# A change to a kernel

A Trainium2 kernel in raw Bass. Each change is traced through the code before it is run; then its result is given, and at the end why.

## The inputs

The reference program's inputs, by name, type and shape:

~~~text
L0_attn_x: float32 [8, 512, 256]
L0_attn_Wq: float32 [256, 256]
L0_attn_bq: float32 [256]
L0_attn_Wk: float32 [256, 256]
L0_attn_bk: float32 [256]
L0_attn_Wv: float32 [256, 256]
L0_attn_bv: float32 [256]
L0_attn_Wo: float32 [256, 256]
L0_attn_bo: float32 [256]
L0_ffn_expert_embeddings: float32 [8, 256]
L0_ffn_first_linear: float32 [8, 512, 256]
L0_ffn_second_linear: float32 [8, 256, 512]
L0_c: float32 [8, 256]
L0_wmod: float32 [256, 1536]
~~~

## The kernel

This version passes the check below. Parts that the changes do not touch are left out, as marked.

~~~python
from collections import namedtuple
from contextlib import ExitStack
import concourse.bass as bass
from concourse import mybir
F32 = mybir.dt.float32
F32R = mybir.dt.float32r
BF16 = mybir.dt.bfloat16
I32 = mybir.dt.int32
U32 = mybir.dt.uint32
ALU = mybir.AluOpType
ACT = mybir.ActivationFunctionType
AX = mybir.AxisListType
P = 128
BATCH, SEQ, D = 8, 512, 256
HEADS, HD = 16, 16
KH = D // P
TILES = SEQ // P
HPH = P // HD
ROWS32 = 32
GROUPS = P // ROWS32
TOKENS = BATCH * SEQ
EXPERTS, INTER = 8, 512
CAP = -(-TOKENS // EXPERTS)
SLOT_TILES = CAP // P
LISTS = EXPERTS * SLOT_TILES
IB = INTER // P
EPS = 1e-5
NO_SLOT = 2 * EXPERTS * CAP - 1
ROW_W, ROW_G = D, D + EXPERTS
ROW = 2 * D + EXPERTS
# ... lines 31 to 33 left out
def batch(h, p):
    return Batch(2 * h + p, h, p)
def is_last(b):
    return bool(b) and isinstance(b.n, int) and b.n == BATCH - 1
def full(ap):
    return ap.bitcast(F32)
def wait(eng, sem, value):
    if isinstance(value, int) and value <= 0:
        return
    eng.wait_ge(sem, value)
def steps(eng, step, tail):
    last = BATCH // 2
# ... lines 46 to 54 left out
def adaln_kernel(nc, x, wqT, wkT, wvT, woT, biases, bo, embT, w1T, w2T, cT, wmod, out):
    rows = nc.dram_tensor("token_rows", (TOKENS, ROW), F32, kind="Internal").ap()
# ... lines 57 to 62 left out
    row_tiles = rows.rearrange("(b t p) r -> b p t r", p=P, t=TILES)
    ctx = ExitStack()
    with ctx:
        def sb(name, shape, dt=F32):
            return ctx.enter_context(nc.sbuf_tensor(name, shape, dt))
        def sem(name):
            return ctx.enter_context(nc.semaphore(name))
# ... lines 70 to 76 left out
        ident = sb("ident", [P, P])
# ... lines 78 to 99 left out
        mod_all = [sb(f"mod_all{p}", [P, 3, D]) for p in range(2)]
# ... lines 101 to 125 left out
        top = sb("top", [P, TILES, 8])
        top_i = sb("top_i", [P, TILES, 8], U32)
        top_f = sb("top_f", [P, TILES, 2])
        gap = sb("gap", [P, TILES])
        e2 = sb("e2", [P, TILES])
# ... lines 131 to 136 stand in the diff
        carry = sb("carry", [P, EXPERTS], BF16)
        slot = sb("slot", [P, TILES, EXPERTS])
        chosen = sb("chosen", [P, 2, TILES, EXPERTS])
# ... lines 140 to 143 left out
        in_list = sb("in_list", [P, 2 * TILES, 3, LISTS], BF16)
# ... lines 145 to 150 left out
        def first(name, shape, dt=F32):
            return first_ctx.enter_context(nc.sbuf_tensor(name, shape, dt))
# ... lines 153 to 161 left out
        qT = [first(f"qT{p}", [P, KH, SEQ]) for p in range(2)]
        k_tok = [first(f"k_tok{p}", [P, TILES - 1, D]) for p in range(2)]
        den_sb = first("den_sb", [HEADS, SEQ])
        h1_hi, h1_lo = (first(f"h1_{part}", [P, KH, SEQ], F32R) for part in ("hi", "lo"))
        xhat = first("xhat", [P, TILES, D])
# ... lines 167 to 172 stand in the diff
            return [sb(f"{name}{q}", shape, dt) for q in range(2)]
        w1_sb, w2_sb = pair("w1_sb", [P, KH, INTER]), pair("w2_sb", [P, IB, D])
        w1_hi, w2_hi = pair("w1_hi", [P, KH, INTER], F32R), pair("w2_hi", [P, IB, D], F32R)
        w1_lo, w2_lo = pair("w1_lo", [P, KH, INTER], F32R), pair("w2_lo", [P, IB, D], F32R)
        xg = pair("xg", [P, SLOT_TILES, ROW])
        aside = pair("aside", [P, SLOT_TILES, EXPERTS + D])
        x_hi, x_lo = pair("x_hi", [P, KH, CAP], F32R), pair("x_lo", [P, KH, CAP], F32R)
        in_hi, in_lo = pair("in_hi", [P, IB, CAP], F32R), pair("in_lo", [P, IB, CAP], F32R)
# ... lines 181 to 188 left out
        two = [ctx.enter_context(nc.psum_tensor(f"bank{i}", [P, 512], F32)) for i in range(2)]
        quad = ctx.enter_context(nc.psum_tensor("quad", [P, GROUPS, 512], F32))
        last2 = [ctx.enter_context(nc.psum_tensor(f"bank{i}", [P, 512], F32)) for i in (6, 7)]
        bank = two + [quad[:, r, :] for r in range(GROUPS)] + last2
# ... lines 193 to 203 stand in the diff
            return ring[0] if is_last(b) else o_bank
        def in_tail(b):
            return isinstance(b.n, int) and b.n >= BATCH - 2
        FH_ORDER, Q_ORDER, K_ORDER, SUM_ORDER = (1, 0), (1, 0), (0, 1), (0, 1)
        V_ORDER, KT_ORDER, RH_ORDER = (0, 1), (0, 1), (0, 1)
        H_BANK, Q_BANK, K_BANK = (ring[1], ring[0]), (ring[1], ring[0]), (ring[1], ring[0])
        V_BANK, KT_BANK, RH_BANK = (ring[1], ring[1]), (ring[0], ring[0]), (ring[0], ring[1])
        DEN_BANK, LOGIT_BANK, COUNT_BANK, LIST_BANK = ring[0], ring[1], ring[0], ring[1]
# ... lines 212 to 221 left out
        names = """
# ... lines 223 to 228 left out
            stats2 mean2 rstd2_on xhat_on h2_on rh_mm lg_mm count_mm list_mm h2T_on logits_on top_on topi_on
            gap_on e2_on small oh_on carry_on sum_on slot_on slots_on lists_on row_on
            tok_on gT_mm x_hi_on x_lo_on m1_mm in_hi_on in_lo_on aside_on w_hi_on w_lo_on w_ld m2_mm y_on scat
        """.split()
# ... lines 233 to 238 stand in the diff
        wmod_in = [sem(f"wmod_in{j}") for j in range(3)]
        x_in = [sem(f"x_in{p}") for p in range(2)]
        ga_in = [sem(f"ga_in{p}") for p in range(2)]
        mod_in = [sem(f"mod_in{p}") for p in range(2)]
        x1_out = [sem(f"x1_out{p}") for p in range(2)]
        rows_out = sem("rows_out")
        w1_in = [sem(f"w1_in{q}") for q in range(2)]
        w2_in = [sem(f"w2_in{q}") for q in range(2)]
        gathered = [[sem(f"gathered{q}_{t}") for t in range(SLOT_TILES)] for q in range(2)]
        SMALL = 18
        held = [0]
        def hold(eng, sem, value):
            wait(eng, sem, value)
            if not isinstance(value, int):
                cell = spare[:, held[0]:held[0] + 1]
                held[0] += 1
                if eng is nc.gpsimd:
                    eng.tensor_tensor(cell, neg_half[:, 0:1], neg_half[:, 0:1], ALU.add)
                else:
                    eng.memset(cell, 0.0)
        block = ctx.enter_context(nc.Block())
        def loads_of(e, q):
# ... lines 261 to 266 stand in the diff
        def _(sp):
            def load_wmod(j):
                sp.dma_start(wmod_sb[j][:, :, :],
# ... lines 270 to 288 left out
            def load_mod(b):
                wait(sp, rows_out, 32 * (b.n - 1))
                sp.dma_start(mod_all[b.p][:, :, :].rearrange("p m d -> p (m d)"),
                             mod_dram[b.n, SB * D:MODS * D].partition_broadcast(P))\
                    .then_inc(mod_in[b.p], 16)
# ... lines 294 to 334 left out
            def step(early, front, attend, route):
# ... lines 336 to 354 left out
                if route:
                    sp.wait_ge(S["row_on"], 2 * (route.n + 1))
# ... lines 357 to 361 left out
            def rows_h(b):
                sp.dma_start(row_tiles[b.n, :, :, 0:ROW_G], h2[:, :, :]).then_inc(rows_out, 16)
            def rows_gate(b):
                sp.dma_start(row_tiles[b.n, :, :, ROW_G:ROW],
                             mod_all[b.p][:, 2, :].unsqueeze(1).to_broadcast([P, TILES, D])).then_inc(rows_out, 16)
            def tail(a, r):
# ... lines 368 to 370 left out
                wait(sp, S["sc_on"], TILES * 2 * BATCH)
                load_expert(0, 0)
                load_expert(1, 1)
                sp.wait_ge(mod_in[a.p], 16 * (a.h + 1))
                rows_gate_end(a)
                sp.wait_ge(S["row_on"], 2 * (r.n + 1))
                rows_h(r)
# ... lines 378 to 385 stand in the diff
            steps(sp, step, tail)
            with sp.Fori(1, EXPERTS // 2) as i:
                load_expert(2 * i, 0)
                load_expert(2 * i + 1, 1)
            wait(sp, S["scat"], 16 * LISTS)
            for p in range(2):
                wait(sp, x1_out[p], 16 * BATCH // 2)
        @block.gpsimd
        def _(gp):
            gp.memset(ident[:, :], 0.0).then_inc(S["ident_on"], 1)
# ... lines 396 to 452 left out
            def gate_weights(b):
                wait(gp, S["wo_mm"], TILES * b.n)
                for k in range(KH):
                    gp.tensor_tensor(wog[:, k, :], wo_sb[:, k, :], ga_all[b.p][:, :], ALU.mult)\
                        .then_inc(S["wog_on"], 1)
            def norm2(b):
                hold(gp, S["mean2"], TILES * (b.n + 1))
                hold(gp, S["xhat_on"], TILES * b.n)
                gp.tensor_scalar(var2[:, :], mv2[:, :, 1], EPS, None, ALU.add).then_inc(S["rstd2_on"], 1)
                gp.tensor_scalar(negm2[:, :], mv2[:, :, 0], -1.0, None, ALU.mult).then_inc(S["rstd2_on"], 1)
# ... lines 463 to 465 left out
                gp.tensor_tensor(shift2[:, :], negm2[:, :], rstd2[:, :], ALU.mult).then_inc(S["rstd2_on"], 1)
            def row_h(b, xhat):
                gp.wait_ge(mod_in[b.p], 16 * (b.h + 1))
                wait(gp, rows_out, 32 * b.n)
                gp.wait_ge(S["xhat_on"], TILES * (b.n + 1))
                shape = [P, TILES, D]
                gp.tensor_tensor(h2[:, :, 0:D], xhat[:, :, :],
                                 mod_all[b.p][:, 1, :].unsqueeze(1).to_broadcast(shape), ALU.mult)\
                    .then_inc(S["h2_on"], 1)
                gp.wait_ge(S["h2_on"], b.n + 1)
                gp.tensor_tensor(h2[:, :, 0:D], h2[:, :, 0:D],
                                 mod_all[b.p][:, 0, :].unsqueeze(1).to_broadcast(shape), ALU.add)\
                    .then_inc(S["row_on"], 1)
# ... lines 479 to 493 left out
            def norm2_tiles(b, at, before):
                hold(gp, S["mean2"], TILES * b.n + at.stop)
                hold(gp, S["xhat_on"], TILES * b.n)
                gp.tensor_scalar(var2[:, at], mv2[:, at, 1], EPS, None, ALU.add).then_inc(S["rstd2_on"], 1)
                gp.tensor_scalar(negm2[:, at], mv2[:, at, 0], -1.0, None, ALU.mult).then_inc(S["rstd2_on"], 1)
                gp.wait_ge(S["rstd2_on"], before + 2)
# ... lines 500 to 513 stand in the diff
                wait(gp, S["gT_mm"], KH * (e - 1))
                wait(gp, S["aside_on"], e - 1)
                for t in range(SLOT_TILES):
                    at = SLOT_TILES * e + t
                    gp.indirect_dma_start(
                        out=xg[q][:, t, :], out_offset=None, in_=rows,
                        in_offset=bass.IndirectOffsetOnAxis(ap=tok_i[:, 0, at:at + 1], axis=0),
                        bounds_check=TOKENS - 1, oob_is_err=False).then_inc(gathered[q][t], 16)
            def scatter(e):
                q = e % 2
                wait(gp, S["scat"], 16 * SLOT_TILES * e)
                for t in range(SLOT_TILES):
                    at = SLOT_TILES * e + t
                    gp.wait_ge(S["y_on"], SLOT_TILES * e + t + 1)
                    gp.indirect_dma_start(
                        out=out_rows,
                        out_offset=bass.IndirectOffsetOnAxis(ap=tok_i[:, 1, at:at + 1], axis=0),
                        in_=y_sb[q][:, t, :], in_offset=None,
# ... lines 532 to 538 stand in the diff
            gather(0)
            gather(1)
            for e in range(2, EXPERTS):
# ... lines 542 to 546 left out
        def _(act):
# ... lines 548 to 555 left out
            def modulate_h(to, done, b, k):
                act.activation(to[:, k, :], H_BANK[k][:, :], ACT.Identity,
                               bias=mod_T[:, 0, k, bass.ds(b.n, 1)],
                               scale=mod_T[:, 1, k, bass.ds(b.n, 1)]).then_inc(S[done], 1)
# ... lines 560 to 563 left out
            def split_weights():
                act.wait_ge(S["w_in"], 16 * 4)
                for j in range(3):
                    act.activation(wqkv_hi[:, j, :, :], wqkv_sb[j], ACT.Copy).then_inc(S["qkv_hi_on"], 1)
            def exp_min(w, out, k, source, done, count):
                act.activation(out[:, k, :], source[:, :], ACT.Relu, bias=neg_b[:, w, k:k + 1],
                               scale=-1.0).then_inc(S[done], 1)
                act.wait_ge(S[done], count + 1)
                act.activation(out[:, k, :], out[:, k, :], ACT.Exp, scale=-1.0).then_inc(S[done], 1)
            def exp_q(b, k):
                done = KH * b.n + Q_ORDER.index(k)
                act.wait_ge(S["q_mm"], done + 1)
                exp_min(0, q_exp, k, q_bank(b, k), "q_expd", 2 * done)
            def exp_k(b, k):
                done = KH * b.n + K_ORDER.index(k)
# ... lines 579 to 681 left out
            def widen_rden():
                wait(act, rden_tok_on, 1)
                act.activation(rden_wide[:, :, :].rearrange("p t (h d) -> p t h d", d=HD),
                               rden_tok[:, :, :].unsqueeze(3).to_broadcast([P, TILES, HEADS, HD]), ACT.Copy)                    .then_inc(rden_wide_on, 1)
            def rden_rows_of(b):
                for k in range(KH):
                    act.wait_ge(rden_turned, k + 1)
                    act.activation(rden[b.p][:, k, :], ring[k][:, :], ACT.Copy).then_inc(rden_all, 1)
# ... lines 690 to 695 left out
            def tail(a, r):
# ... lines 697 to 706 left out
                x1_tiles(a, xhat_end, range(TILES - 1, TILES))
# ... lines 708 to 710 left out
            def turn_rows(e, q):
                for k in range(KH):
                    act.wait_ge(S["gT_mm"], KH * e + k + 1)
                    act.activation(x_hi[q][:, k, :], bank[k][:, :], ACT.Copy)\
# ... lines 715 to 720 stand in the diff
                act.activation(w1_hi[q][:, :, :], w1_sb[q][:, :, :], ACT.Copy).then_inc(S["w_hi_on"], 1)
                wait(act, w2_in[q], loads_of(e, q))
                act.activation(w2_hi[q][:, :, :], w2_sb[q][:, :, :], ACT.Copy).then_inc(S["w_hi_on"], 1)
            def relu(e, q):
                for i in range(IB):
                    act.wait_ge(S["m1_mm"], IB * e + i + 1)
                    act.activation(in_hi[q][:, i, :], bank[2 + i][:, :], ACT.Relu)\
                        .then_inc(S["in_hi_on"], 1)
            def next_expert(e, q):
                relu(e, q)
# ... lines 731 to 737 stand in the diff
                next_expert(2 * i, 0)
                next_expert(2 * i + 1, 1)
            next_expert(EXPERTS - 2, 0)
            relu(EXPERTS - 1, 1)
        @block.tensor
        def _(pe):
# ... lines 744 to 758 left out
            def project_biases():
# ... lines 760 to 763 left out
                mm(bank[7][:, 0:D], ones[0:1, 0:P], bo_row[:, :], start=False, stop=True).then_inc(S["bo_mm"], 1)
# ... lines 765 to 841 left out
            def turn_rden(b):
                wait(pe, S["k_tok_on"], 2 * BATCH)
                wait(pe, S["v_on"], 4 * BATCH)
                wait(pe, S["lists_on"], BATCH - 2)
                wait(pe, rden_wide_on, 1)
                for k in range(KH):
                    for t in range(TILES):
                        last = nc.tensor.transpose(ring[k][:, tok(t)], rden_wide[:, t, k * P:(k + 1) * P],
                                                   ident[:, :])
                    last.then_inc(rden_turned, 1)
            def scores(b, t):
# ... lines 853 to 857 left out
                for k in range(KH):
                    for r in range(GROUPS):
                        if k == 0 and r % 2 == 0:
                            wait(pe, S["masked"], 2 * (TILES * b.n + t) - 1 + r // 2)
                        at = slice(ROWS32 * r, ROWS32 * (r + 1))
# ... lines 863 to 866 left out
            def numerator(b, t):
# ... lines 868 to 885 left out
            def heads_of(b, t, k):
                for h in range(HPH):
                    head = k * HPH + h
                    at = 32 * (h // 2)
# ... lines 890 to 895 left out
            def update_state(b, t):
                if t == 0:
                    if is_first(b):
                        wait(pe, S["modT_on"], 2)
                    pe.wait_ge(S["k_tok_on"], 2 * (b.n + 1))
                    pe.wait_ge(S["v_on"], 4 * (b.n + 1))
                wait(pe, S["state_on"], (TILES - 1) * b.n + t)
                for k in range(KH):
                    last = mm(kv_bank[:, k * P:(k + 1) * P].rearrange("p (a b c) -> p a b c", b=2, c=HD),
                              k_tok[b.p][:, t, k * P:(k + 1) * P],
                              v_pad[b.p][:, t, k * HPH // 2:(k + 1) * HPH // 2, 0:4:3, :],
                              start=(t == 0 and k == 0), stop=(t == TILES - 2), skip_group_check=True)
                last.then_inc(S["kv_mm"], 1)
            def out_project(b, t):
                pe.wait_ge(S["oT_on"], TILES * b.n + t + 1)
                pe.wait_ge(S["wog_on"], KH * (b.n + 1))
                if is_last(b):
                    wait(pe, S["x1_on"], TILES * b.n + t)
                    wait(pe, rden_all, KH)
                for k in range(KH):
                    last = mm(x1_bank(b)[:, 0:D], oT[t % 2][:, k, :], wog[:, k, :], start=(k == 0),
                              stop=(k == KH - 1))
                last.then_inc(S["wo_mm"], 1)
# ... lines 919 to 924 left out
            def turn_tile(b, t):
                if t == 0:
                    wait(pe, S["masked"], 2 * TILES * BATCH)
                pe.wait_ge(S["xhat_on"], TILES * b.n + t + 1)
                for k in range(KH):
                    last = nc.tensor.transpose(quad[:, t, tok(k)], xhat_end[:, t, k * P:(k + 1) * P], ident[:, :])
                last.then_inc(S["rh_mm"], 1)
            def logits_tile(b, t):
                pe.wait_ge(S["h2T_on"], KH * b.n + KH * (t + 1))
                for k in range(KH):
                    last = mm(END_LOGITS[:, t * EXPERTS:(t + 1) * EXPERTS], h2T_end[:, k, tok(t)],
                              emb_sb[:, k, :], start=(k == 0), stop=(k == KH - 1))
                if t == TILES - 1:
                    last.then_inc(S["lg_mm"], 1)
# ... lines 939 to 945 left out
            def route_counts(b):
# ... lines 947 to 951 left out
                for t in range(TILES - 1):
                    mm(count_bank(b)[:, (t + 1) * EXPERTS:n].rearrange("p (t e) -> p t e", e=EXPERTS), ones_bf[:, :],
                       both_bf[:, t:t + 1, :].to_broadcast([P, TILES - 1 - t, EXPERTS]), start=False, stop=False,
                       skip_group_check=True)
                mm(count_bank(b)[:, 0:n].rearrange("p (t e) -> p t e", e=EXPERTS), ones_bf[:, :],
                   carry[:, :].unsqueeze(1).to_broadcast([P, TILES, EXPERTS]),
                   start=False, stop=True, skip_group_check=True).then_inc(S["count_mm"], 1)
            def route_lists(b):
# ... lines 960 to 967 stand in the diff
                    first_step(front)
                    return
                if front and isinstance(front.n, int) and front.n == 1:
                    pe.wait_ge(S["v_on"], 4)
                    pe.wait_ge(S["k_tok_on"], 2)
                if attend:
                    scores(attend, 0)
                if front:
                    wait(pe, S["k_tok_on"], 2 * front.n)
                    front_h(front, 1)
                    if route:
                        wait(pe, S["lists_on"], route.n)
# ... lines 980 to 1048 left out
                if front:
                    pe.wait_ge(S["v_on"], 4 * front.n + 2)
                    front_v(front, 1)
                    if route:
                        pe.wait_ge(S["slot_on"], route.n + 1)
                    else:
                        if is_last(front):
                            wait(pe, rden_tok_on, 1)
                        else:
                            pe.wait_ge(S["den_on"], front.n + 1)
# ... lines 1059 to 1100 stand in the diff
            def product(out, a, b, first, last):
                (a_hi, a_lo), (b_hi, b_lo) = a, b
                mm(out, a_hi, b_hi, start=first, stop=False)
                mm(out, a_lo, b_hi, start=False, stop=False)
                return mm(out, a_hi, b_lo, start=False, stop=last)
            def turn_rows(e, q):
                wait(pe, S["x_lo_on"], KH * e)
                for t in range(SLOT_TILES):
                    wait(pe, gathered[q][t], loads_of(e, q))
                    for k in range(KH):
                        last = nc.tensor.transpose(bank[k][:, tok(t)], xg[q][:, t, k * P:(k + 1) * P],
                                                   ident[:, :])
                        if t == SLOT_TILES - 1:
                            last.then_inc(S["gT_mm"], 1)
            def up(e, q):
                pe.wait_ge(S["x_lo_on"], KH * (e + 1))
                pe.wait_ge(S["w_lo_on"], 2 * e + 1)
                for i in range(IB):
                    wait(pe, S["in_lo_on"], IB * (e - 1) + i + 1)
                    cols = slice(i * P, (i + 1) * P)
                    for k in range(KH):
                        last = product(bank[2 + i][:, :], (w1_hi[q][:, k, cols], w1_lo[q][:, k, cols]),
                                       (x_hi[q][:, k, :], x_lo[q][:, k, :]), k == 0, k == KH - 1)
                    last.then_inc(S["m1_mm"], 1)
            def down(e, q):
                pe.wait_ge(S["in_lo_on"], IB * (e + 1))
                pe.wait_ge(S["w_lo_on"], 2 * e + 2)
                for t in range(SLOT_TILES):
                    wait(pe, S["y_on"], SLOT_TILES * e + t - 1)
                    for i in range(IB):
# ... lines 1131 to 1139 stand in the diff
                up(2 * i - 1, 1)
                turn_rows(2 * i, 0)
                down(2 * i - 1, 1)
                up(2 * i, 0)
                turn_rows(2 * i + 1, 1)
                down(2 * i, 0)
            up(EXPERTS - 1, 1)
            down(EXPERTS - 1, 1)
        @block.vector
        def _(dve):
# ... lines 1150 to 1152 left out
            v.tensor_scalar(c_exp[:, :, :], c_exp[:, :, :], 1.0, None, ALU.add).then_inc(S["silu_on"], 1)
# ... lines 1154 to 1156 left out
            v.tensor_tensor(silu[:, :, :], c_sb[:, :, :], c_exp[:, :, :], ALU.mult).then_inc(S["silu_on"], 1)
# ... lines 1158 to 1165 left out
            v.tensor_reduce(odd_head[:, :], same_head[:, :].rearrange("p (g s d) -> p g s d", s=2, d=HD)[:, :, 1, 0],
                            AX.X, ALU.add).then_inc(S["of_on"], 1)
# ... lines 1168 to 1237 left out
            def q_max(b, k):
                done = KH * b.n + Q_ORDER.index(k)
# ... lines 1240 to 1260 left out
            def normalise(b, t):
                if t == 0:
                    if is_last(b):
                        wait(dve, rden_all, KH)
                    else:
                        dve.wait_ge(rden_in[b.p], 16 * HPH * (b.h + 1))
                dve.wait_ge(S["oT_mm"], TILES * b.n + t + 1)
                wait(dve, S["wo_mm"], TILES * b.n + t - 1)
                v.tensor_tensor(oT[t % 2][:, :, :], o_bank[:, 0:KH * P].rearrange("p (k i) -> p k i", k=KH),
                                rden[b.p][:, :, tok(t)], ALU.mult).then_inc(S["oT_on"], 1)
            def mask(b, t):
                if t == 0 and isinstance(b.n, int) and b.n == 0:
                    wait(dve, S["mod_out"], 16)
                wait(dve, S["oT_mm"], TILES * b.n + t - 1)
                for a in range(2):
                    dve.wait_ge(S["sc_on"], 2 * (TILES * b.n + t) + a + 1)
                    v.tensor_tensor(sT[t % 2][:, 8 * a:8 * (a + 1), :].rearrange("p (r s) i -> p r (s i)", s=2),
                                    quad[:, 2 * a:2 * a + 2, :].rearrange("p r (k c) -> p (r k) c", k=KH),
                                    causal[:, :, :].rearrange("p s i -> p (s i)").unsqueeze(1)
                                    .to_broadcast([P, 4, 2 * P]), ALU.mult).then_inc(S["masked"], 1)
# ... lines 1281 to 1287 left out
            def residual(b, t):
                if t == 0:
                    dve.wait_ge(S["xb_on"], b.n + 1)
                dve.wait_ge(S["wo_mm"], TILES * b.n + t + 1)
                v.tensor_tensor(x1[b.p][:, t, :], x1_bank(b)[:, 0:D], x1[b.p][:, t, :], ALU.add)\
                    .then_inc(S["x1_on"], 1)
                dve.wait_ge(S["x1_on"], TILES * b.n + t + 1)
                v.bn_stats(stat2[:, t, :], x1[b.p][:, t, :]).then_inc(S["stats2"], 1)
            def mean2_tile(b, t):
                hold(dve, S["stats2"], TILES * b.n + t + 1)
                v.bn_aggr(mv2[:, t, :], stat2[:, t, :]).then_inc(S["mean2"], 1)
            def mean2(b):
                hold(dve, S["stats2"], TILES * (b.n + 1))
                for t in range(TILES):
                    v.bn_aggr(mv2[:, t, :], stat2[:, t, :]).then_inc(S["mean2"], 1)
            def chain(b):
                done = [0]
                def mark(ins, sync=True):
                    ins.then_inc(S["small"], 1)
                    done[0] += 1
                    if sync:
                        wait(dve, S["small"], SMALL * b.n + done[0])
                return done, mark
            te = [P, TILES, EXPERTS]
            def keep_logits(b):
                dve.wait_ge(S["lg_mm"], b.n + 1)
                v.tensor_copy(logits[:, :, :],
                              logit_bank(b)[:, 0:TILES * EXPERTS].rearrange("p (t e) -> p t e", t=TILES))\
                    .then_inc(S["logits_on"], 1)
            def route_top(b):
                hold(dve, S["logits_on"], b.n + 1)
# ... lines 1319 to 1339 stand in the diff
                                            in0=w12[:, 1, :].unsqueeze(2).to_broadcast(te), scalar=0.0,
                                            in1=one_hot[:, 1, :, :], op0=ALU.is_gt, op1=ALU.mult))
                v.tensor_tensor(both_bf[:, :, :], one_hot[:, 0, :, :], one_hot[:, 1, :, :], ALU.add)\
# ... lines 1343 to 1348 stand in the diff
            def keep_carry(b):
                dve.wait_ge(S["oh_on"], b.n + 1)
                v.tensor_reduce(tiles_sum[:, :], both_bf[:, :, :].rearrange("p t e -> p e t"), AX.X, ALU.add)\
                    .then_inc(S["sum_on"], 1)
                dve.wait_ge(S["sum_on"], b.n + 1)
                dve.wait_ge(S["count_mm"], b.n + 1)
                v.tensor_tensor(carry[:, :], carry[:, :], tiles_sum[:, :], ALU.add).then_inc(S["carry_on"], 1)
            def route_slots(b, mark):
# ... lines 1357 to 1360 left out
                v.scalar_tensor_tensor(out=slot[:, :, :], in0=count, scalar=float(CAP), in1=slot[:, :, :],
                                       op0=ALU.is_le, op1=ALU.mult).then_inc(S["slot_on"], 1)
                dve.wait_ge(S["slot_on"], b.n + 1)
# ... lines 1364 to 1368 left out
            def route_places(b, mark):
# ... lines 1370 to 1373 left out
                shape = [P, 2 * TILES, LISTS]
# ... lines 1375 to 1388 left out
            def route_lists(b):
                dve.wait_ge(S["list_mm"], b.n + 1)
                v.tensor_tensor(lists[:, :, :], list_bank(b)[:, 0:3 * LISTS].rearrange("p (a l) -> p a l", a=3),
                                lists[:, :, :], ALU.add).then_inc(S["lists_on"], 1)
# ... lines 1393 to 1407 left out
            def step(early, front, attend, route):
# ... lines 1409 to 1453 left out
                if route:
                    done, mark = chain(route)
# ... lines 1456 to 1460 left out
                if route:
                    route_weights(route, mark)
                    route_slots(route, mark)
                if attend:
                    residual(attend, 2)
                if route:
# ... lines 1467 to 1515 stand in the diff
                .then_inc(S["tok_on"], 1)
            dve.wait_ge(S["tok_on"], 2)
            v.tensor_copy(tok_i[:, 0, :], tok_f[:, 0, :]).then_inc(S["tok_on"], 1)
            v.tensor_tensor(tok_i[:, 1, :], tok_f[:, 1, :], tok_f[:, 0, :], ALU.add).then_inc(S["tok_on"], 1)
            def weights_lo(e, q, w, raw, hi, lo):
                dve.wait_ge(S["w_hi_on"], 2 * e + w + 1)
                v.tensor_tensor(lo[q][:, :, :], raw[q][:, :, :], full(hi[q][:, :, :]), ALU.subtract)\
                    .then_inc(S["w_lo_on"], 1)
            def rows_lo(e, q):
                for k in range(KH):
                    dve.wait_ge(S["x_hi_on"], KH * e + k + 1)
                    v.tensor_tensor(x_lo[q][:, k, :], bank[k][:, :], full(x_hi[q][:, k, :]), ALU.subtract)\
                        .then_inc(S["x_lo_on"], 1)
            def relu_lo(e, q):
                for i in range(IB):
                    dve.wait_ge(S["in_hi_on"], IB * e + i + 1)
# ... lines 1532 to 1534 left out
            def weigh(e, q, tiles):
                for t in tiles:
                    if t == 0:
                        dve.wait_ge(S["aside_on"], e + 1)
# ... lines 1539 to 1541 left out
                        wait(dve, S["scat"], 16 * SLOT_TILES * (e - 1))
                    dve.wait_ge(S["m2_mm"], SLOT_TILES * e + t + 1)
                    v.scalar_tensor_tensor(out=y_sb[q][:, t, :], in0=bank[6 + t % 2][:, 0:D],
                                           scalar=w_now[q][:, t:t + 1], in1=aside[q][:, t, EXPERTS:],
                                           op0=ALU.mult, op1=ALU.mult).then_inc(S["y_on"], 1)
            def next_expert(e, q):
                relu_lo(e, q)
                rows_lo(e + 1, 1 - q)
                weigh(e, q, range(2))
                weights_lo(e + 1, 1 - q, 0, w1_sb, w1_hi, w1_lo)
                weigh(e, q, range(2, SLOT_TILES))
# ... lines 1553 to 1559 stand in the diff
            next_expert(1, 1)
            with dve.Fori(1, EXPERTS // 2 - 1) as i:
                next_expert(2 * i, 0)
# ... lines 1563 to 1565 left out
            weigh(EXPERTS - 1, 1, range(SLOT_TILES))
# ... lines 1567 to 1590 left out
~~~

## The check

Each version is built for the chip and then run in the instruction-level simulator with its race detector on. The run must end, and the outputs must be finite and agree with the reference within bounds. A version can fail by a data race, a semaphore race, a deadlock, NaN or inf, wrong values, a read of memory that it has not written, or a refusal by the build. The simulator fills memory that was never written with NaN and refuses most reads of bytes that still belong to an earlier tile. The race detector takes semaphore waits and drains, with what follows from them, as order. Queue order serves between TensorE's matmuls and transposes, except in the row-tile case below; on another engine it does not order a compute instruction's write after an earlier compute instruction's read, whatever the distance. It also counts as data races, when nothing orders them, two engines on one PSUM bank and 32-partition quadrant, reads included; two matmuls from different row tiles of one tiling mode into one bank and quadrant; and two Pool instructions in which different Q7 cores both read or both write the same 16 partitions, the cores being counted from each operand's start partition. A wait on an engine's compute instruction covers its earlier compute instructions. Most reads of SBUF or PSUM bytes last written under another tensor's name are refused, padding included.

## Change 1, to the kernel above

~~~diff
--- before.py
+++ after.py
@@ -131,6 +131,7 @@
         w12 = sb("w12", [P, 2, TILES])
         wsum = sb("wsum", [P, TILES])
         one_hot = sb("one_hot", [P, 2, TILES, EXPERTS])
+        weights_end = sb("weights_end", [P, TILES, EXPERTS])
         weighted = sb("weighted", [P, 2, TILES, EXPERTS])
         both_bf = sb("both_bf", [P, TILES, EXPERTS], BF16)
         tiles_sum = sb("tiles_sum", [P, EXPERTS])
@@ -167,6 +168,7 @@
         qk = kcum
         xhat_end = q_exp[:, :, :].rearrange("p k i -> p (k i)").rearrange("p (t d) -> p t d", d=D)
         h2T_end = kcum
+        h_end = qT[0][:, :, :].rearrange("p k i -> p (k i)").rearrange("p (t d) -> p t d", d=D)
         rden_wide = xn
         first_ctx.close()
         def pair(name, shape, dt=F32):
@@ -193,11 +195,11 @@
         ring = bank[0:2]
         kv_bank = last2[0]
         o_bank = last2[1]
-        END_LOGITS = quad[:, 3, 2 * P:2 * P + TILES * EXPERTS]
+        END_LOGITS = kv_bank[:, 0:TILES * EXPERTS]
         def logit_bank(b):
             return END_LOGITS if is_last(b) else ring[1] if in_tail(b) else LOGIT_BANK
         def count_bank(b):
-            return ring[1] if in_tail(b) else COUNT_BANK
+            return o_bank if is_last(b) else ring[1] if in_tail(b) else COUNT_BANK
         def list_bank(b):
             return ring[1] if in_tail(b) else LIST_BANK
         def x1_bank(b):
@@ -233,6 +235,8 @@
         S = {n: sem(n) for n in names}
         rden_tok_on, rden_turned, rden_all = sem("rden_tok_on"), sem("rden_turned"), sem("rden_all")
         rden_wide_on = sem("rden_wide_on")
+        h_end_on, weights_end_on = sem("h_end_on"), sem("weights_end_on")
+        first_turned, first_hi_on, first_lo_on = sem("first_turned"), sem("first_hi_on"), sem("first_lo_on")
         gb_out = sem("gb_out")
         den_out, den_in, rden_out = sem("den_out"), sem("den_in"), sem("rden_out")
         rden_in = [sem(f"rden_in{p}") for p in range(2)]
@@ -261,6 +265,10 @@
             return 16 * (e // 2 + 1) if isinstance(e, int) else (e + 2 - q) * 8
         def tok(t):
             return slice(t * P, (t + 1) * P)
+        def half(n):
+            return slice(n * CAP // 2, (n + 1) * CAP // 2)
+        def turned_half(k, n):
+            return bank[6 * n + k][:, 0:CAP // 2]
         def wide(ap, shape):
             return ap.to_broadcast(shape)
         @block.sync
@@ -378,8 +386,10 @@
                 rows_gate(r)
                 sp.wait_ge(S["x1_on"], TILES * (a.n + 1))
                 sp.dma_start(out_tiles[a.n], x1[a.p][:, :, :]).then_inc(x1_out[a.p], 16)
-                sp.wait_ge(S["row_on"], 2 * (a.n + 1))
-                rows_h(a)
+                sp.wait_ge(h_end_on, 4)
+                sp.dma_start(row_tiles[a.n, :, :, 0:ROW_W], h_end).then_inc(rows_out, 16)
+                sp.wait_ge(weights_end_on, 1)
+                sp.dma_start(row_tiles[a.n, :, :, ROW_W:ROW_G], weights_end[:, :, :]).then_inc(rows_out, 16)
             def rows_gate_end(b):
                 sp.dma_start(row_tiles[b.n, :, :, ROW_G:ROW],
                              mod_all[b.p][:, 2, :].unsqueeze(1).to_broadcast([P, TILES, D])).then_inc(gb_out, 16)
@@ -500,14 +510,26 @@
                 gp.tensor_tensor(rstd2[:, at], var2[:, at], neg_half[:, at], ALU.pow).then_inc(S["rstd2_on"], 1)
                 gp.wait_ge(S["rstd2_on"], before + 3)
                 gp.tensor_tensor(shift2[:, at], negm2[:, at], rstd2[:, at], ALU.mult).then_inc(S["rstd2_on"], 1)
+            def row_h_end(b, at, before):
+                gp.wait_ge(S["xhat_on"], TILES * b.n + at.stop)
+                shape = [P, at.stop - at.start, D]
+                gp.tensor_tensor(h_end[:, at, :], xhat_end[:, at, :],
+                                 mod_all[b.p][:, 1, :].unsqueeze(1).to_broadcast(shape), ALU.mult)\
+                    .then_inc(h_end_on, 1)
+                gp.wait_ge(h_end_on, before + 1)
+                gp.tensor_tensor(h_end[:, at, :], h_end[:, at, :],
+                                 mod_all[b.p][:, 0, :].unsqueeze(1).to_broadcast(shape), ALU.add)\
+                    .then_inc(h_end_on, 1)
             def tail(a, r):
+                gate_weights(a)
                 x_and_bias(a)
                 norm2(r)
-                gate_weights(a)
                 row_h(r, xhat)
                 norm2_tiles(a, slice(0, TILES - 1), 4 * a.n)
                 norm2_tiles(a, slice(TILES - 1, TILES), 4 * a.n + 4)
-                row_h(a, xhat_end)
+                gp.wait_ge(mod_in[a.p], 16 * (a.h + 1))
+                row_h_end(a, slice(0, TILES - 1), 0)
+                row_h_end(a, slice(TILES - 1, TILES), 2)
             steps(gp, step, tail)
             def gather(e):
                 q = e % 2
@@ -532,7 +554,7 @@
                         bounds_check=TOKENS - 1, oob_is_err=False, compute_op=ALU.add)\
                         .then_inc(S["scat"], 16)
             wait(gp, S["tok_on"], 4)
-            wait(gp, rows_out, 32 * BATCH - 16)
+            wait(gp, rows_out, 32 * BATCH)
             wait(gp, gb_out, 16)
             for p in range(2):
                 wait(gp, x1_out[p], 16 * BATCH // 2)
@@ -715,6 +737,16 @@
                         .then_inc(S["x_hi_on"], 1)
                 wait(act, S["y_on"], SLOT_TILES * (e - 1))
                 act.activation(aside[q][:, :, :], xg[q][:, :, ROW_W:ROW], ACT.Copy).then_inc(S["aside_on"], 1)
+            def first_rows():
+                for n in range(2):
+                    if n == 0:
+                        act.wait_ge(first_turned, 1)
+                    for k in range(KH):
+                        if n == 1:
+                            act.wait_ge(S["gT_mm"], k + 1)
+                        act.activation(x_hi[0][:, k, half(n)], turned_half(k, n), ACT.Copy)\
+                            .then_inc(S["x_hi_on"] if n else first_hi_on, 1)
+                act.activation(aside[0][:, :, :], xg[0][:, :, ROW_W:ROW], ACT.Copy).then_inc(S["aside_on"], 1)
             def weights_hi(e, q):
                 wait(act, S["m2_mm"], SLOT_TILES * (e - 1))
                 wait(act, w1_in[q], loads_of(e, q))
@@ -731,7 +763,7 @@
                 turn_rows(e + 1, 1 - q)
                 weights_hi(e + 1, 1 - q)
             weights_hi(0, 0)
-            turn_rows(0, 0)
+            first_rows()
             next_expert(0, 0)
             next_expert(1, 1)
             with act.Fori(1, EXPERTS // 2 - 1) as i:
@@ -960,8 +992,9 @@
                 pe.wait_ge(S["slots_on"], b.n + 1)
                 for c in range(2 * TILES):
                     last = mm(list_bank(b)[:, 0:3 * LISTS], in_slot[:, c, :],
-                              in_list[:, c, :, :].rearrange("p a l -> p (a l)"), start=(c == 0),
-                              stop=(c == 2 * TILES - 1))
+                              in_list[:, c, :, :].rearrange("p a l -> p (a l)"),
+                              start=(c == 0 and not is_last(b)),
+                              stop=(c == 2 * TILES - 1 and (is_last(b) or not in_tail(b))))
                 last.then_inc(S["list_mm"], 1)
             def step(early, front, attend, route):
                 if front and is_first(front):
@@ -1059,42 +1092,44 @@
                     front_kt(front, 1)
                 if attend:
                     numerator(attend, 3)
+                if is_last(front):
+                    scores(front, 0)
                 if route:
                     pe.wait_ge(S["v_on"], 4 * front.n + 4)
                     route_lists(route)
             def tail(a, r):
-                scores(a, 0)
-                turn_rden(a)
                 out_project(r, 3)
                 update_state(a, 0)
                 scores(a, 1)
+                turn_rden(a)
                 update_state(a, 1)
                 numerator(a, 0)
                 scores(a, 2)
+                out_project(a, 0)
                 numerator(a, 1)
-                out_project(a, 0)
-                update_state(a, 2)
                 scores(a, 3)
-                numerator(a, 2)
-                out_project(a, 1)
                 wait(pe, rden_all, KH)
                 route_h(r, RH_ORDER[0])
-                numerator(a, 3)
+                out_project(a, 1)
+                numerator(a, 2)
                 pe.wait_ge(S["h2T_on"], KH * r.n + 1)
                 route_h(r, RH_ORDER[1])
+                update_state(a, 2)
                 out_project(a, 2)
                 route_logits(r)
+                numerator(a, 3)
                 out_project(a, 3)
+                turn_tile(a, 0)
                 pe.wait_ge(S["logits_on"], r.n + 1)
                 route_counts(r)
-                for t in range(TILES - 1):
-                    turn_tile(a, t)
-                for t in range(TILES - 1):
+                turn_tile(a, 1)
+                turn_tile(a, 2)
+                logits_tile(a, 0)
+                turn_tile(a, 3)
+                for t in range(1, TILES):
                     logits_tile(a, t)
-                turn_tile(a, TILES - 1)
-                logits_tile(a, TILES - 1)
+                pe.wait_ge(S["slot_on"], r.n + 1)
                 route_lists(r)
-                wait(pe, S["lists_on"], BATCH - 1)
                 route_counts(a)
                 route_lists(a)
             steps(pe, step, tail)
@@ -1131,9 +1166,35 @@
                         last = product(bank[6 + t % 2][:, 0:D], (in_hi[q][:, i, tok(t)], in_lo[q][:, i, tok(t)]),
                                        (w2_hi[q][:, i, :], w2_lo[q][:, i, :]), i == 0, i == IB - 1)
                     last.then_inc(S["m2_mm"], 1)
-            wait(pe, S["lists_on"], BATCH)
-            turn_rows(0, 0)
-            up(0, 0)
+            def first_up():
+                def turn(t):
+                    pe.wait_ge(gathered[0][t], 16)
+                    for k in range(KH):
+                        last = nc.tensor.transpose(turned_half(k, t // 2)[:, tok(t % 2)], xg[0][:, t, k * P:(k + 1) * P],
+                                                   ident[:, :])
+                        if t == SLOT_TILES - 1:
+                            last.then_inc(S["gT_mm"], 1)
+                    return last
+                def up_half(i, n):
+                    cols = slice(i * P, (i + 1) * P)
+                    for k in range(KH):
+                        last = product(bank[2 + i][:, half(n)], (w1_hi[0][:, k, cols], w1_lo[0][:, k, cols]),
+                                       (x_hi[0][:, k, half(n)], x_lo[0][:, k, half(n)]), k == 0, k == KH - 1)
+                    return last
+                turn(0)
+                turn(1).then_inc(first_turned, 1)
+                pe.wait_ge(S["w_lo_on"], 1)
+                turn(2)
+                pe.wait_ge(first_lo_on, KH)
+                for i in range(IB):
+                    if i == 2:
+                        turn(3)
+                    up_half(i, 0)
+                pe.wait_ge(S["x_lo_on"], KH)
+                for i in range(IB):
+                    up_half(i, 1).then_inc(S["m1_mm"], 1)
+            wait(pe, S["lists_on"], BATCH - 1)
+            first_up()
             turn_rows(1, 1)
             down(0, 0)
             with pe.Fori(1, EXPERTS // 2) as i:
@@ -1319,21 +1380,21 @@
                 for t in range(TILES):
                     v.max(top[:, t, :], logits[:, t, :]).then_inc(S["top_on"], 1)
                 hold(dve, S["top_on"], TILES * (b.n + 1))
+                v.tensor_tensor(gap[:, :], top[:, :, 1], top[:, :, 0], ALU.subtract).then_inc(S["gap_on"], 1)
                 for t in range(TILES):
                     v.max_index(top_i[:, t, :], top[:, t, :], logits[:, t, :]).then_inc(S["topi_on"], 1)
-                v.tensor_tensor(gap[:, :], top[:, :, 1], top[:, :, 0], ALU.subtract).then_inc(S["gap_on"], 1)
             jte = [P, 2, TILES, EXPERTS]
             def by_choice(ap):
                 return ap.unsqueeze(3).to_broadcast(jte)
             def route_choose(b, mark):
                 dve.wait_ge(S["topi_on"], TILES * (b.n + 1))
-                mark(v.tensor_copy(top_f[:, :, :], top_i[:, :, 0:2]))
+                mark(v.tensor_copy(top_f[:, :, :], top_i[:, :, 0:2]), sync=False)
+                dve.wait_ge(S["e2_on"], b.n + 1)
+                mark(v.tensor_scalar(wsum[:, :], e2[:, :], 1.0, None, ALU.add))
                 mark(v.tensor_tensor(one_hot[:, :, :, :],
                                      iota_exp[:, :].unsqueeze(1).unsqueeze(1).to_broadcast(jte),
                                      by_choice(top_f[:, :, :].rearrange("p t j -> p j t")), ALU.is_equal),
                      sync=False)
-                dve.wait_ge(S["e2_on"], b.n + 1)
-                mark(v.tensor_scalar(wsum[:, :], e2[:, :], 1.0, None, ALU.add))
                 mark(v.reciprocal(w12[:, 0, :], wsum[:, :]))
                 mark(v.tensor_tensor(w12[:, 1, :], e2[:, :], w12[:, 0, :], ALU.mult))
                 mark(v.scalar_tensor_tensor(out=one_hot[:, 1, :, :],
@@ -1343,6 +1404,10 @@
                     .then_inc(S["oh_on"], 1)
             def route_weights(b, mark):
                 mark(v.tensor_tensor(weighted[:, :, :, :], one_hot[:, :, :, :], by_choice(w12[:, :, :]), ALU.mult))
+                if is_last(b):
+                    v.tensor_tensor(weights_end[:, :, :], weighted[:, 0, :, :], weighted[:, 1, :, :], ALU.add)\
+                        .then_inc(weights_end_on, 1)
+                    return
                 wait(dve, rows_out, 32 * b.n)
                 v.tensor_tensor(h2[:, :, D:D + EXPERTS], weighted[:, 0, :, :], weighted[:, 1, :, :], ALU.add)\
                     .then_inc(S["row_on"], 1)
@@ -1467,49 +1532,59 @@
                     route_places(route, mark)
                 if attend:
                     normalise(attend, 3)
-                if route:
-                    keep_carry(route)
-                    route_lists(route)
+                if is_last(front):
+                    mask(front, 0)
+                if route:
+                    if not is_last(front):
+                        keep_carry(route)
+                    if not is_last(front):
+                        route_lists(route)
                 if route:
                     assert done[0] == SMALL, done
             def tail(a, r):
-                mask(a, 0)
+                before = batch(r.h - 1, 1)
                 residual(r, 3)
-                mean2(r)
+                route_lists(before)
                 keep_state(a, 0)
                 mask(a, 1)
+                mean2(r)
                 normalise(a, 0)
                 keep_state(a, 1)
                 mask(a, 2)
+                residual(a, 0)
                 normalise(a, 1)
-                residual(a, 0)
+                mask(a, 3)
+                residual(a, 1)
+                normalise(a, 2)
                 keep_state(a, 2)
-                mask(a, 3)
-                normalise(a, 2)
-                residual(a, 1)
-                normalise(a, 3)
                 residual(a, 2)
                 for t in range(TILES - 1):
                     mean2_tile(a, t)
+                keep_carry(before)
                 keep_logits(r)
                 route_top(r)
+                normalise(a, 3)
+                done, mark = chain(r)
+                route_choose(r, mark)
                 residual(a, 3)
                 mean2_tile(a, TILES - 1)
-                for b in (r, a):
-                    if b is a:
-                        keep_logits(b)
-                        route_top(b)
-                    done, mark = chain(b)
-                    route_choose(b, mark)
-                    route_weights(b, mark)
-                    route_slots(b, mark)
-                    route_places(b, mark)
-                    assert done[0] == SMALL, done
-                    if b is r:
-                        keep_carry(b)
-                    route_lists(b)
+                route_weights(r, mark)
+                route_slots(r, mark)
+                keep_carry(r)
+                route_places(r, mark)
+                assert done[0] == SMALL, done
+                keep_logits(a)
+                route_top(a)
+                done, mark = chain(a)
+                route_choose(a, mark)
+                route_weights(a, mark)
+                route_slots(a, mark)
+                dve.wait_ge(S["list_mm"], r.n + 1)
+                route_places(a, mark)
+                assert done[0] == SMALL, done
+                route_lists(a)
             steps(dve, step, tail)
-            dve.wait_ge(S["lists_on"], BATCH)
+            dve.wait_ge(S["lists_on"], BATCH - 1)
             v.scalar_tensor_tensor(out=tok_f[:, 0, :], in0=lists[:, 0, :], scalar=float(P), in1=lists[:, 1, :],
                                    op0=ALU.mult, op1=ALU.add).then_inc(S["tok_on"], 1)
             v.tensor_scalar(tok_f[:, 1, :], lists[:, 2, :], -float(TOKENS), float(TOKENS), ALU.mult, ALU.add)\
@@ -1553,7 +1628,11 @@
                 weights_lo(e + 1, 1 - q, 1, w2_sb, w2_hi, w2_lo)
             weights_lo(0, 0, 0, w1_sb, w1_hi, w1_lo)
             weights_lo(0, 0, 1, w2_sb, w2_hi, w2_lo)
-            rows_lo(0, 0)
+            for n in range(2):
+                for k in range(KH):
+                    dve.wait_ge(S["x_hi_on"] if n else first_hi_on, k + 1)
+                    v.tensor_tensor(x_lo[0][:, k, half(n)], turned_half(k, n), full(x_hi[0][:, k, half(n)]),
+                                    ALU.subtract).then_inc(S["x_lo_on"] if n else first_lo_on, 1)
             for p in range(2):
                 dve.wait_ge(x1_out[p], 16 * BATCH // 2)
             next_expert(0, 0)
~~~

### Trace

1. The hunks in order:
- New SBUF `weights_end` (4*8*4 = 128 B). `h_end` is a view of `qT[0]`.
- `END_LOGITS` moves from quad bank 3 to `kv_bank` (bank 6). `count_bank` of batch 7 moves from `ring[1]` to `o_bank` (bank 7).
- Five semaphores; `half`, `turned_half`.
- SP stores `h_end` and `weights_end` for batch 7.
- Pool: `row_h_end`, `gate_weights(a)` first, `rows_out` target 256.
- ACT: `first_rows`.
- PE: list groups of 6 and 7 joined in `ring[1]`, `scores(front, 0)` moved into the last step, tail reordered, `first_up`.
- DVE: gap earlier, chain reordered, `weights_end`, one mask and the carry and list work moved, tail reordered, split low parts for expert 0.

2. Batches in the tail: r = 6, a = 7, before = `batch(2, 1)` = 5. `lists_on` gives 5 from batches 0..4, 6 from `route_lists(before)`, 7 from `route_lists(a)`. `turn_rden` waits 6, and the final PE and DVE waits use 7. Each is reachable. The 6 comes after `residual(r, 3)`, whose product `out_project(r, 3)` precedes `turn_rden` on PE.

3. Does the joined list group keep its bits? `route_lists(r)` starts at c = 0 with no stop; `route_lists(a)` has start False and stops at c = 7. Between them PE issues only `route_counts(a)`, which goes to bank 7. The PSUM page of the Trainium skill says that a start clears bits of its own bank and quadrants only, so bank 1 keeps its partial sums. The sum enters `lists` once, after `list_mm` 8. Batch 5 is not in_tail, so its group is closed as before.

4. The count of batch 6 shares bank 1 with that list. PE waits `slot_on` 7 before `route_lists(r)`, and the read `in0=count` increments it. Then `dve.wait_ge(S["list_mm"], r.n + 1)` stands before `route_places(a)`, replacing the wait formerly supplied by `route_lists(r)`. The writes inside `route_places` and the end of `route_slots` are left out; no printed line contradicts this placement.

5. Bank 6: can `logits_tile(a, 0)` meet `keep_state(a, 2)`? The tile waits for `h2T_on` 16, which rests on turn 0, which waits `xhat_on` 29. That rests on `mean2_tile(a, ...)`, issued after `keep_state(a, 2)` on DVE. A wait covers earlier DVE instructions, so the read is over. Each logits group finishes before the next start in that bank, and only bits are cleared.

6. Bank 7: `route_counts(a)` follows `out_project(a, 3)`, which waits `oT_on` 32, so `normalise(a, 3)` has read `o_bank`.

7. Quad: turn 0 waits `masked` 64, all masks. The early `scores(front, 0)` waits masked 55 and 56, given by `mask(attend, 3)` earlier in that step; `mask(front, 0)` waits its `sc_on` and `oT_mm` 27, already issued by PE. Its q and k waits are left out.

8. Is there a cycle between PE and DVE in the tail?
- `mask(a, 1)` gives 60, letting `scores(a, 2)` run. `out_project(a, 0)` then serves `residual(a, 0)`, which stands after `mask(a, 2)`.
- `scores(a, 3)` needs 62 from `mask(a, 2)`. `mask(a, 3)` needs `oT_mm` 30, from `numerator(a, 1)`.
- `out_project(a, 1)` needs `x1_on` 29; `residual(a, 1)` needs `wo_mm` 30.
- `numerator(a, 2)`, `update_state(a, 2)` and `out_project(a, 2)` then serve `normalise(a, 2)`, `keep_state(a, 2)` and `residual(a, 2)`.
- `keep_logits(r)` needs `route_logits(r)`, before `numerator(a, 3)`; `normalise(a, 3)` follows; `out_project(a, 3)` gives `residual(a, 3)`.
No cycle between these two queues.

9. ACT joins at one point: `route_choose(r)` waits `e2_on` 7 before `residual(a, 3)` and `mean2_tile(a, 3)`. If ACT issued the exp of batch 6 after `x1_tiles(a, xhat_end, range(TILES - 1, TILES))`, this would hang. The ten ACT lines before that call are left out, so the question stays open, with no printed line showing a cycle.

10. Carry: `keep_carry(before)` runs before `route_choose(r)` rewrites `both_bf`. `keep_carry(r)` waits `count_mm` 7, given by PE after turn 0, which needs only `mean2` of tiles 0..2. `route_choose(a)` comes later, so no write meets the PE read.

11. DVE chain: top_f is marked unsynced (1), wsum is synced (2) and covers it, one_hot is unsynced (3), and reciprocal (4) reads a waited wsum and covers one_hot. The number of marks stays 18. The gap write for 7 follows the `e2_on` 7 wait, so ACT has read the old gap.

12. Rows: batches 0..6 give 7*32 = 224, and the two new stores give 256 = `32 * BATCH`. The columns 0:256, 256:264 and 264: are disjoint. `h_end_on` runs 1, 2, 3, 4 with waits 1 and 3, and SP waits 4. `weights_end` is written under its own name after the synced `weighted`. `row_on` reaches 14 for `rows_h(r)`.

13. `h_end` lies in the region reused after `first_ctx.close()`. w1_sb and w2_sb take its first 16 KiB, and the high and low weights the next 32 KiB. ACT's `weights_hi(0, 0)` has no wait on `rows_out`, so an overlap of `qT[0]` with expert 0's weight buffers would be a race with the SP store. The nine lines that allocate before `qT` are left out, and the offset cannot be formed. Overlap with `xg` would be closed by `rows_out` 256.

14. `first_up`: turns 0 and 1 fill columns 0:256 of banks 0 and 1; turns 2 and 3 fill banks 6 and 7. The `lists_on` 7 wait covers DVE reads of all four. ACT reads bank k after `first_turned`, and DVE reads it after `first_hi_on` k+1, so the pair never shares a bank. For half 1 the semaphores are `gT_mm`, `x_hi_on` and `x_lo_on`, ending at 2 each, as later experts expect.

15. Expert 0's second half restarts banks 2..5 with a start. Columns 0:256 are finished by then, and only bits are cleared. ACT reads bank 2+i after `m1_mm` i+1. `down(0, 0)` writes banks 6 and 7 after `x_lo_on` 2, so both readers are done. `aside` reads `xg[0]` after `gT_mm` 2, which covers all four gathers.

16. All visible counts and bank hand-overs balance. The riskiest visible access is the logits write in bank 6, closed by `xhat_on` 29 through `mean2`. The remaining doubts are the address of `qT[0]` (a race) and ACT's place for the exp (a hang). The forecast is a pass.

Verdict before the run: it passes the check (chance of passing: 70 in 100).

### Result

The version passed the check. It also gave the right result on a Trainium2 chip.

## Why change 1 passed

A near version failed with a data race:

~~~text
PsumBankConflict: PSUM bank conflict (core 0): PE WRITE(bank0) and the earlier Activation READ(bank0) both use PSUM bank 0, partitions 0-31, and nothing orders them: the earlier instruction is Activation instruction #271 and engine PE is only synchronized with Activation instructions through #269.
Prior Instruction I-1567 : ACT Activation wait:S[first_turned]>=1 out=[dt.float32r@x_hi0_set:[[1024, 128], [1, 256]]] in=[dt.float32@bank0_set:[[512, 128], [1, 256]], 0, 1, 0] func=ActivationFunctionType.Copy  update:S[first_hi_on]++1
[cut]
~~~

From that version to this one:

~~~diff
--- before.py
+++ after.py
@@ -268,4 +268,6 @@
         def half(n):
             return slice(n * CAP // 2, (n + 1) * CAP // 2)
+        def turned_half(k, n):
+            return bank[6 * n + k][:, 0:CAP // 2]
         def wide(ap, shape):
             return ap.to_broadcast(shape)
@@ -743,5 +745,5 @@
                         if n == 1:
                             act.wait_ge(S["gT_mm"], k + 1)
-                        act.activation(x_hi[0][:, k, half(n)], bank[k][:, half(n)], ACT.Copy)\
+                        act.activation(x_hi[0][:, k, half(n)], turned_half(k, n), ACT.Copy)\
                             .then_inc(S["x_hi_on"] if n else first_hi_on, 1)
                 act.activation(aside[0][:, :, :], xg[0][:, :, ROW_W:ROW], ACT.Copy).then_inc(S["aside_on"], 1)
@@ -1169,5 +1171,5 @@
                     pe.wait_ge(gathered[0][t], 16)
                     for k in range(KH):
-                        last = nc.tensor.transpose(bank[k][:, tok(t)], xg[0][:, t, k * P:(k + 1) * P],
+                        last = nc.tensor.transpose(turned_half(k, t // 2)[:, tok(t % 2)], xg[0][:, t, k * P:(k + 1) * P],
                                                    ident[:, :])
                         if t == SLOT_TILES - 1:
@@ -1630,5 +1632,5 @@
                 for k in range(KH):
                     dve.wait_ge(S["x_hi_on"] if n else first_hi_on, k + 1)
-                    v.tensor_tensor(x_lo[0][:, k, half(n)], bank[k][:, half(n)], full(x_hi[0][:, k, half(n)]),
+                    v.tensor_tensor(x_lo[0][:, k, half(n)], turned_half(k, n), full(x_hi[0][:, k, half(n)]),
                                     ALU.subtract).then_inc(S["x_lo_on"] if n else first_lo_on, 1)
             for p in range(2):
~~~

The easiest place to break is `turn(2)` in `first_up`. Before it PE waits only for `S["w_lo_on"]` 1 and its gather, yet ACT has been free to read turned rows since `first_turned` 1.

The line that keeps it right is `return bank[6 * n + k][:, 0:CAP // 2]`. ACT and DVE read half 0 from banks 0 and 1, while `turn(2)` writes banks 6 and 7.

The near version used `bank[k][:, tok(t)]`, so `turn(2)` wrote columns 256 to 383 of bank 0 while ACT read columns 0 to 255. The message names that ACT read, #271, with `first_turned` and `first_hi_on`. It prints the PE side only as a write of bank0. `turn(2)` is the likely one, since `turn(3)` stands behind `first_lo_on` 2. #269 is likely the `w1_hi` copy behind `w_lo_on` 1.

The rule is one PSUM bank and 32-partition quadrant, whatever the columns. It comes from the stated check and the message, and the PSUM page of the Trainium skill agrees.

Half 1 is safe because its readers wait for `gT_mm` or `x_hi_on`. PE's `x_lo_on` 2 wait stands before later writes to all four banks. The near version on a chip: not run.

The trace in hindsight. The forecast was right. Step 14 decided it: half 0 sits in banks 0 and 1, half 1 in banks 6 and 7. It never said that `turn(2)` can run beside ACT's read, and step 16 ranked the bank 6 logits write as riskiest instead.

Step 10 is false in "needs only `mean2` of tiles 0..2": `turn_tile(a, 0)` also waits for `masked` 64, and `route_counts(r)` waits for `logits_on` 7. Both are met earlier on DVE, so the conclusion holds.

Step 9 is false in "ACT joins at one point": ACT also gives `rden_all`, which `normalise(a, 0)` on DVE and `route_h(r, RH_ORDER[0])` on PE wait for. The run shows that these waits are met too.

Steps 4, 7, 9 and 13 rested on left-out lines. The run settles the two doubts left open: the tail did not hang at `e2_on` 7, and the simulator found no race between the `h_end` store and the expert 0 weight buffers.

To carry over. When the halves of a PSUM tile are handed over separately so that TensorE fills one while ScalarE or VectorE reads the other, check that the halves lie in different banks or 32-partition quadrants, or that a wait orders the write after the read; disjoint columns do not separate them.
